# A change to a kernel

A Trainium2 kernel in raw Bass. Each change is traced through the code before it is run; then its result is given, and at the end why.

## The kernel

This version passes the check below. Parts that the changes do not touch are left out, as marked.

~~~python
from contextlib import ExitStack
import concourse.bass as bass
from concourse import mybir
ALU = mybir.AluOpType
ACT = mybir.ActivationFunctionType
F32 = mybir.dt.float32
BF16 = mybir.dt.bfloat16
I32 = mybir.dt.int32
U32 = mybir.dt.uint32
U16 = mybir.dt.uint16
# ... lines 11 to 17 stand in the diff
MASKED = -1e38
LOWEST = -1e37
# ... lines 20 to 30 stand in the diff
    NT, NB, NG, GP, RT = z["tiles"], z["blocks"], z["groups"], z["gp"], z["rec_tiles"]
    NH = NB + 1
    D = a["x"].shape[1]
    DE0 = a["edge64"].shape[2]
# ... lines 35 to 41 stand in the diff
    recs_pt = recs.rearrange("(p t) w -> p t w", t=RT)
    with ExitStack() as top:
        def sb(name, shape, dt=F32, ctx=top):
            return ctx.enter_context(nc.sbuf_tensor(name, shape, dt))
        def sem(name, ctx=top):
            return ctx.enter_context(nc.semaphore(name))
        banks = [top.enter_context(nc.psum_tensor(f"bank{i}", [P, 512], F32)) for i in range(8)]
        opened = sem("opened")
        def wait_alone(eng, *waits):
            waits = [(on, eng.to_reg(count)) for on, count in waits]
            eng.wait_ge(opened, 1)
            for on, count in waits:
                eng.wait_ge(on, count)
        iota = sb("iota", [P, P])
        lane = sb("lane", [P, 1])
        ident = sb("ident", [P, P])
        ones = sb("ones", [P, P])
        zeros_bf = sb("zeros_bf", [P, 512], BF16)
# ... lines 60 to 68 stand in the diff
        src_i = sb("src_i", [P, NT], I32, mid)
        place = sb("place", [P, NT, REC], I32, mid)
        s_all = sb("s_all", [P, NB, W0], F32, mid)
        with ExitStack() as ctx:
            dst_i = sb("dst_i", [P, NT], I32, ctx)
            hi_i = sb("hi_i", [P, NT], I32, ctx)
            hi_bf = sb("hi_bf", [P, NT], BF16, ctx)
# ... lines 76 to 82 stand in the diff
            gmin = sb("gmin", [P, GP], F32, ctx)
            gmax = sb("gmax", [P, GP], F32, ctx)
            blk_i = sb("blk_i", [P, GP], I32, ctx)
# ... lines 86 to 90 left out
            below = sb("below", [P, P], F32, ctx)
# ... lines 92 to 94 left out
            best = sb("best", [P, 2, NB], F32, ctx)
            lo = sb("lo", [P, NB], F32, ctx)
            cnt = sb("cnt", [P, NH], F32, ctx)
# ... lines 98 to 103 stand in the diff
            dve_done = sem("dve_done", ctx)
            blank_ready = sem("blank_ready", ctx)
# ... lines 106 to 113 stand in the diff
                sp.dma_start(dst_g[:], a["dst_groups"]).then_inc(idx_in, 16)
                sp.dma_start(dst_i[:], a["dst"]).then_inc(idx_in, 16)
                sp.dma_start(src_i[:], a["src"]).then_inc(idx_in, 16)
                sp.wait_ge(blank_ready, 1)
                for j in range(8):
                    sp.dma_start(recs_pt[:, j * (RT // 8):(j + 1) * (RT // 8), :], blank[:]).then_inc(blanked, 16)
                sp.wait_ge(blanked, 8 * 16)
            @block.gpsimd
            def _(pool):
# ... lines 123 to 136 stand in the diff
                def link(ins):
                    done[0] += 1
                    ins.then_inc(dve_done, 1)
                    dve.wait_ge(dve_done, done[0])
# ... lines 141 to 145 left out
                link(v.memset(ones[:], 1.0))
                link(v.memset(zeros_bf[:], 0.0))
# ... lines 148 to 154 stand in the diff
                link(v.tensor_copy(iota_h[:], iota_i[:, 0:NH]))
                link(v.tensor_scalar(ident[:], iota[:], lane[:, 0:1], None, ALU.is_equal))
                link(v.tensor_scalar(below[:], iota[:], lane[:, 0:1], None, ALU.is_gt))
                dve.wait_ge(idx_in, 3 * 16)
# ... lines 159 to 183 left out
                link(v.tensor_copy(a_end[:], cum[:, 0:NB]))
                link(v.tensor_tensor(cum[:, 0:NB], cum[:, 0:NB], cnt[:, 0:NB], ALU.subtract))
                link(v.tensor_copy(a_start[:], cum[:, 0:NB]))
# ... lines 187 to 193 stand in the diff
                base = done[0]
                with dve.Fori(0, NH) as h:
                    v.tensor_scalar(same[:], hi_bf[:], iota_h[:, bass.ds(h, 1)], None, ALU.is_equal).then_inc(dve_done, 1)
                    dve.wait_ge(dve_done, h * 2 + (base + 1))
# ... lines 198 to 205 stand in the diff
                link(v.tensor_scalar(cnt_i[:], cnt_i[:], shift, None, ALU.logical_shift_right))
# ... lines 207 to 215 stand in the diff
                    v.tensor_scalar(same[:], hi_bf[:], iota_h[:, bass.ds(h, 1)], None, ALU.is_equal).then_inc(dve_done, 1)
                    dve.wait_ge(dve_done, h * 3 + (base2 + 1))
                    v.tensor_tensor_scan(rank_h[:], same[:], same[:], first[:, bass.ds(h, 1)],
                                         ALU.add, ALU.max).then_inc(dve_done, 1)
                    wait_alone(dve, (dve_done, h * 3 + (base2 + 2)))
                    v.copy_predicated(rank[:], same[:].bitcast(U16), rank_h[:]).then_inc(dve_done, 1)
                    dve.wait_ge(dve_done, h * 3 + (base2 + 3))
# ... lines 223 to 231 stand in the diff
            with nc.semaphore("dbg") as dbg, nc.Block() as block:
                @block.sync
                def _(sp):
                    sp.dma_start(a["o_place"], place[:]).then_inc(dbg, 16)
# ... lines 236 to 242 left out
        with ExitStack() as ctx:
# ... lines 244 to 253 left out
            s_kept = sem("s_kept", ctx)
            block = ctx.enter_context(nc.Block())
            s_ps = banks[0]
            def span(eng, d):
                col = bass.ds(d, 1)
                lo = eng.value_load(a_start[0:1, col], min_val=0, max_val=NG * NB)
                hi = eng.value_load(a_end[0:1, col], min_val=1, max_val=NG * NB)
                skip = eng.value_load(a_skip[0:1, col], min_val=0, max_val=2 * int(FAR))
                return lo, hi, skip
# ... lines 263 to 275 left out
            def _(pool):
                with pool.Fori(0, NB) as d:
                    lo, hi, skip = span(pool, d)
                    with pool.Fori(lo, hi) as i:
                        for k in range(GA):
                            wait_alone(pool, (idx_ready[k], i + 1), (summed[k], i))
                            pool.indirect_dma_start(
                                out=rows[:, k, 0:D], out_offset=None, in_=a["x"],
                                in_offset=bass.IndirectOffsetOnAxis(ap=src_slot[k][:].bitcast(U32), axis=0),
                            ).then_inc(x_in[k], 16)
            @block.scalar
            def _(act):
                with act.Fori(0, NB) as d:
                    lo, hi, skip = span(act, d)
                    with act.Fori(lo, hi) as i:
# ... lines 291 to 298 stand in the diff
                v.tensor_scalar(nodes_here[:], iota[:], -float(P), None, ALU.add).then_inc(nodes_ready, 1)
                with dve.Fori(0, NB) as d:
                    lo, hi, skip = span(dve, d)
# ... lines 302 to 305 left out
                    with dve.Fori(lo, hi) as i:
                        for k in range(GA):
# ... lines 308 to 313 stand in the diff
                    lo, hi, skip = span(pe, d)
                    pe.wait_ge(s_kept, d)
                    nc.tensor.matmul(s_ps[:, 0:W0], zeros_bf[:, 0:P], zeros_bf[:, 0:W0], start=True, stop=False,
# ... lines 317 to 331 left out
        with ExitStack() as ctx:
# ... lines 333 to 337 left out
            row = {n: sb(f"row_{n}", [P, D], F32, ctx) for n in
# ... lines 339 to 343 left out
            b_mlp = sb("b_mlp", [P, 3, KC], F32, ctx)
            w_node = sb("w_node", [P, KC, D], F32, ctx)
# ... lines 346 to 352 stand in the diff
            u = sb("u", [P, D], F32, ctx)
            u2 = sb("u2", [P, D], F32, ctx)
# ... lines 355 to 367 left out
            dve_done = sem("dve_done2", ctx)
            f_in = [sem(f"f_in{k}", ctx) for k in range(GA)]
            y_ready = [sem(f"y_ready{k}", ctx) for k in range(GA)]
# ... lines 371 to 377 stand in the diff
            block = ctx.enter_context(nc.Block())
            STEPS = NT // GA
            assert PER >= 1
# ... lines 381 to 386 left out
            def _(sp):
# ... lines 388 to 398 left out
                    for n in range(3):
                        load(w_mlp[:, n, c, :], a[f"mlp_W{n}"][c * P:(c + 1) * P, :])
# ... lines 401 to 407 stand in the diff
                def load_x(d):
                    sp.wait_ge(nx["x1"], d)
                    sp.dma_start(x_blk[:], a["x"][bass.ds(d * P, P), :]).then_inc(nx["x"], 16)
                with sp.Fori(0, NB) as d:
# ... lines 412 to 440 stand in the diff
                        mm(banks[k][:, 0:D + 1], feats[:, k, :], w_edge[:], start=True, stop=False)
                        mm(banks[k][:, 0:D + 1], ones_bf[0:3, :], b_parts[0:3, :], start=False, stop=True).then_inc(y_ready[k], 1)
# ... lines 443 to 453 left out
                def turn(out, src, done):
                    for c in range(KC):
                        ins = nc.tensor.transpose(out[:, c * P:(c + 1) * P], src(c), ident[:])
                    ins.then_inc(nx[done], 1)
# ... lines 458 to 470 left out
                def back(d):
                    pe.wait_ge(nx["res2"], d + 1)
                    turn(ND, lambda c: h_t[:, c, :], "back")
# ... lines 474 to 476 left out
                def hidden(d):
                    pe.wait_ge(nx["x1t"], d + 1)
                    for c in range(KC):
                        ins = mm(ND[:, 0:D], x1_t[:, c, :], w_node[:, c, :], start=(c == 0), stop=(c == KC - 1))
                    ins.then_inc(nx["hid"], 1)
# ... lines 482 to 500 stand in the diff
                    act.wait_ge(nx["sps"], d)
                    s.copy(s_cur[:], s_all[:, bass.ds(d, 1), :].squeeze(1)).then_inc(nx["s"], 1)
# ... lines 503 to 509 left out
                def layer(n):
                    def fn(d):
                        act.wait_ge(nx[f"y{n}"], d + 1)
                        for m in range(KC):
                            ins = s.activation(y_t[:, m, :], YT[:, m * P:(m + 1) * P], ACT.Relu if n < 2 else ACT.Identity,
                                               bias=b_mlp[:, n, m:m + 1])
# ... lines 516 to 524 left out
                def deviation(*norms):
                    def fn(d):
                        for n in norms:
                            act.wait_ge(nx["var"], d * 3 + n + 1)
                            s.activation(std[:], mv[:, 1:2], ACT.Sqrt, bias=eps[n][:, 0:1]).then_inc(nx["std"], 1)
                    return fn
                skip = lambda d: None
# ... lines 532 to 541 stand in the diff
                v = nc.vector
                done = [0]
                def link(ins):
                    done[0] += 1
                    ins.then_inc(dve_done, 1)
                    dve.wait_ge(dve_done, done[0])
# ... lines 548 to 560 left out
                for n in range(3):
                    link(v.tensor_copy(part_bf[:], b_edge[:]))
                    link(v.tensor_copy(part_f[:], part_bf[:]))
                    link(v.tensor_tensor(b_edge[:], b_edge[:], part_f[:], ALU.subtract))
# ... lines 565 to 576 stand in the diff
                    count[0] += 1
                    ins.then_inc(nx["dve"], 1)
                    wait_alone(dve, (nx["dve"], d * NDV + count[0]))
# ... lines 580 to 606 left out
                def table(d):
# ... lines 608 to 616 left out
                    assert count[0] == NDV, count[0]
                skip = lambda d: None
# ... lines 619 to 628 stand in the diff
                def _(sp):
                    sp.dma_start(a["o_x1"], x1_all[:]).then_inc(dbg, 16)
                    sp.dma_start(a["o_p"], p_all[:]).then_inc(dbg, 16)
                    sp.dma_start(a["o_tab"], nodetab).then_inc(dbg, 16)
                    sp.dma_start(a["o_recs"], recs).then_inc(dbg, 16)
                    sp.dma_start(a["o_place"], place[:]).then_inc(dbg, 16)
# ... lines 635 to 822 stand in the diff
            y = sb("y", [P, D], F32, ctx)
# ... lines 824 to 858 left out
                    def step(ins):
                        count[0] += 1
                        ins.then_inc(step_done, 1)
                        wait_alone(dve, (step_done, d * NDV + count[0]))
# ... lines 863 to 881 left out
    more = z["tiles"] * P - n_edges
# ... lines 883 to 886 left out
    ins = dict(
        x=np.pad(f["x"], ((0, none + P - n_nodes), (0, 0))),
        src=lanes(f["src"]),
        dst=lanes(f["dst"]),
        dst_groups=groups.reshape(P, z["gp"], GA * P),
        edge64=np.ascontiguousarray(e64.reshape(z["tiles"], P, -1).transpose(1, 0, 2)),
# ... lines 893 to 905 left out
        ins[n] = f[f"L0_gnn_ln_{n}"].reshape(1, -1)
# ... lines 907 to 920 left out
~~~

## The check

Each version is built for the chip and then run in the instruction-level simulator with its race detector on. The run must end, and the outputs must be finite and agree with the reference within bounds. A version can fail by a data race, a semaphore race, a deadlock, NaN or inf, wrong values, a read of memory that it has not written, or a refusal by the build. The simulator fills memory that was never written with NaN and refuses most reads of bytes that still belong to an earlier tile.

## Change 1, to the kernel above

~~~diff
--- before.py
+++ after.py
@@ -11,7 +11,9 @@
 AX = mybir.AxisListType
 P = 128
 GA = 4
-GC = 8
+GC = 4
+TURN = 4
+GR = 2 * GA
 SLOPE = 0.2
 LN_EPS = 1e-6
 RES_EPS = 1e-5
@@ -20,11 +22,11 @@
 REC = 4
 def sizes(n_nodes, n_edges):
     tiles = -(-n_edges // P)
-    tiles = -(-tiles // GA) * GA
+    tiles = -(-tiles // GR) * GR
     blocks = -(-n_nodes // P)
     groups = tiles // GA
     buckets = blocks + 1
-    bucket_groups = tiles * P // (GC * P) + 1 + buckets
+    bucket_groups = -(-(tiles // GC + buckets + TURN) // (2 * TURN)) * 2 * TURN
     return dict(tiles=tiles, blocks=blocks, groups=groups, gp=-(-groups // P), rec_tiles=bucket_groups * GC)
 def build(nc, a, n_nodes, n_edges, debug=None):
     z = sizes(n_nodes, n_edges)
@@ -35,7 +37,8 @@
     W0 = D + DE0
     KC = D // P
     HW = D + 2
-    PER = NT // GA // NB
+    PER = NT // GR // NB * 2
+    NGC = RT // GC
     FAR = 4096.0
     nodetab = nc.dram_tensor("nodetab", [NB * P, HW], F32, kind="Internal").ap()
     recs = nc.dram_tensor("recs", [P * RT, REC], I32, kind="Internal").ap()
@@ -60,9 +63,9 @@
         a_start = sb("a_start", [P, NB], I32)
         a_end = sb("a_end", [P, NB], I32)
         a_skip = sb("a_skip", [P, NB], I32)
-        c_start = sb("c_start", [P, NH], I32)
-        c_end = sb("c_end", [P, NH], I32)
-        p_all = sb("p_all", [P, NB])
+        c_turns = sb("c_turns", [P, 2], I32)
+        c_block = sb("c_block", [P, NGC], I32)
+        p_all = sb("p_all", [P, NH])
         x1_all = sb("x1_all", [P, NB, D])
         mid = top.enter_context(ExitStack())
         dst_f = sb("dst_f", [P, NT], F32, mid)
@@ -76,7 +79,6 @@
             same = sb("same", [P, NT], BF16, ctx)
             rank_h = sb("rank_h", [P, NT], F32, ctx)
             rank = sb("rank", [P, NT], F32, ctx)
-            low_i = sb("low_i", [P, NT], I32, ctx)
             tot = sb("tot", [P, NH], F32, ctx)
             first = sb("first", [P, NH], F32, ctx)
             dst_g = sb("dst_g", [P, GP, GA * P], I32, ctx)
@@ -98,6 +100,12 @@
             cnt_i = sb("cnt_i", [P, NH], I32, ctx)
             cum = sb("cum", [P, NH], F32, ctx)
             zrow = sb("zrow", [P, NH], F32, ctx)
+            diag = sb("diag", [P, NH], F32, ctx)
+            end_col = sb("end_col", [P, 1], F32, ctx)
+            turns_i = sb("turns_i", [P, 1], I32, ctx)
+            gnum_c = sb("gnum_c", [P, NGC], F32, ctx)
+            gnum_ci = sb("gnum_ci", [P, NGC], I32, ctx)
+            past = sb("past", [P, NGC], F32, ctx)
             blank = sb("blank", [P, RT // 8, REC], I32, ctx)
             idx_in = sem("idx_in", ctx)
             iota_done = sem("iota_done", ctx)
@@ -106,8 +114,8 @@
             blanked = sem("blanked", ctx)
             cand_ready = sem("cand_ready", ctx)
             best_ready = sem("best_ready", ctx)
-            tot_ready = sem("tot_ready", ctx)
-            first_ready = sem("first_ready", ctx)
+            counts_ready = sem("counts_ready", ctx)
+            sums_ready = sem("sums_ready", ctx)
             block = ctx.enter_context(nc.Block())
             @block.sync
             def _(sp):
@@ -123,14 +131,17 @@
                 nc.gpsimd.iota(iota_i[:], pattern=[[1, P]], base=0, channel_multiplier=0).then_inc(iota_done, 1)
                 nc.gpsimd.iota(lane_i[:], pattern=[[1, 1]], base=0, channel_multiplier=1).then_inc(iota_done, 1)
                 nc.gpsimd.iota(gnum_i[:], pattern=[[1, GP]], base=0, channel_multiplier=GP).then_inc(iota_done, 1)
+                nc.gpsimd.iota(gnum_ci[:], pattern=[[1, NGC]], base=0, channel_multiplier=0).then_inc(iota_done, 1)
                 pool.wait_ge(cand_ready, 1)
                 nc.gpsimd.partition_all_reduce(best[:].rearrange("p a b -> p (a b)"), cand[:].rearrange("p a b -> p (a b)"),
                                                P, bass.bass_isa.ReduceOp.max).then_inc(best_ready, 1)
             @block.tensor
             def _(pe):
-                pe.wait_ge(tot_ready, 1)
+                pe.wait_ge(counts_ready, 1)
                 nc.tensor.matmul(banks[0][:, 0:NH], below[:], tot[:], start=True, stop=True)
-                nc.tensor.matmul(banks[1][:, 0:NH], ones[:], tot[:], start=True, stop=True).then_inc(first_ready, 1)
+                nc.tensor.matmul(banks[1][:, 0:NH], ones[:], tot[:], start=True, stop=True).then_inc(sums_ready, 1)
+                pe.wait_ge(counts_ready, 2)
+                nc.tensor.matmul(banks[2][:, 0:NGC], ones[0:NB, :], past[0:NB, :], start=True, stop=True).then_inc(sums_ready, 1)
             @block.vector
             def _(dve):
                 done = [0]
@@ -148,7 +159,7 @@
                 link(v.memset(zrow[:], 0.0))
                 link(v.memset(place[:], 0))
                 link(v.memset(rank[:], 1.0))
-                dve.wait_ge(iota_done, 3)
+                dve.wait_ge(iota_done, 4)
                 link(v.tensor_copy(iota[:], iota_i[:]))
                 link(v.tensor_copy(lane[:], lane_i[:]))
                 link(v.tensor_copy(gnum[:], gnum_i[:]))
@@ -187,7 +198,9 @@
                 link(v.tensor_tensor(lo[:], lo[:], cum[:, 0:NB], ALU.subtract))
                 link(v.tensor_scalar(a_skip[:], lo[:], FAR, None, ALU.add))
                 link(v.tensor_copy(dst_f[:], dst_i[:]))
-                link(v.tensor_copy(place[:, :, 1], dst_i[:]))
+                link(v.tensor_scalar(place[:, :, 1], dst_f[:], float(NB * P - 1), None, ALU.min))
+                v.memset(p_all[:], 0.0).then_inc(dve_done, 1)
+                done[0] += 1
                 link(v.tensor_scalar(hi_i[:], src_i[:], 7, None, ALU.logical_shift_right))
                 link(v.tensor_scalar(place[:, :, 0], src_i[:], P - 1, None, ALU.bitwise_and))
                 link(v.tensor_copy(hi_bf[:], hi_i[:]))
@@ -198,8 +211,8 @@
                     v.tensor_reduce(tot[:, bass.ds(h, 1)], same[:], AX.X, ALU.add).then_inc(dve_done, 1)
                     dve.wait_ge(dve_done, h * 2 + (base + 2))
                 done[0] = base + 2 * NH
-                v.memset(cnt[:], 0.0).then_inc(tot_ready, 1)
-                dve.wait_ge(first_ready, 1)
+                v.memset(cnt[:], 0.0).then_inc(counts_ready, 1)
+                dve.wait_ge(sums_ready, 1)
                 link(v.tensor_scalar(cnt[:], banks[1][:, 0:NH], float(GC * P - 1), None, ALU.add))
                 link(v.tensor_copy(cnt_i[:], cnt[:]))
                 shift = (GC * P).bit_length() - 1
@@ -207,9 +220,18 @@
                 link(v.tensor_copy(cnt[:], cnt_i[:]))
                 link(v.tensor_scalar(cnt[:], cnt[:], 1.0, None, ALU.max))
                 link(v.tensor_tensor_scan(cum[:], cnt[:], zrow[:], 0.0, ALU.add, ALU.add))
-                link(v.tensor_copy(c_end[:], cum[:]))
+                link(v.tensor_copy(gnum_c[:], gnum_ci[:]))
+                link(v.tensor_tensor(diag[:], ident[:, 0:NH], cum[:], ALU.mult))
+                link(v.tensor_reduce(end_col[:], diag[:], AX.X, ALU.add))
+                v.tensor_scalar(past[:], gnum_c[:], end_col[:, 0:1], None, ALU.is_ge).then_inc(counts_ready, 1)
+                dve.wait_ge(sums_ready, 2)
+                link(v.tensor_scalar(end_col[:], cum[:, NB - 1:NB], float(TURN - 1), None, ALU.add))
+                link(v.tensor_copy(turns_i[:], end_col[:]))
+                link(v.tensor_scalar(turns_i[:], turns_i[:], TURN.bit_length() - 1, None, ALU.logical_shift_right))
+                link(v.tensor_scalar(c_turns[:, 0:1], turns_i[:], 2, None, ALU.max))
+                link(v.tensor_scalar(c_turns[:, 1:2], c_turns[:, 0:1], 1, None, ALU.subtract))
+                link(v.tensor_copy(c_block[:], banks[2][:, 0:NGC]))
                 link(v.tensor_tensor(cum[:], cum[:], cnt[:], ALU.subtract))
-                link(v.tensor_copy(c_start[:], cum[:]))
                 link(v.scalar_tensor_tensor(first[:], cum[:], float(GC * P), banks[0][:, 0:NH], ALU.mult, ALU.add))
                 base2 = done[0]
                 with dve.Fori(0, NH) as h:
@@ -223,9 +245,9 @@
                 done[0] = base2 + 3 * NH
                 link(v.tensor_scalar(rank[:], rank[:], -1.0, None, ALU.add))
                 link(v.tensor_copy(hi_i[:], rank[:]))
-                link(v.tensor_scalar(low_i[:], hi_i[:], P - 1, None, ALU.bitwise_and))
+                link(v.tensor_scalar(dst_i[:], hi_i[:], P - 1, None, ALU.bitwise_and))
                 link(v.tensor_scalar(hi_i[:], hi_i[:], 7, None, ALU.logical_shift_right))
-                link(v.tensor_copy(rank[:], low_i[:]))
+                link(v.tensor_copy(rank[:], dst_i[:]))
                 link(v.tensor_copy(rank_h[:], hi_i[:]))
                 link(v.scalar_tensor_tensor(place[:, :, 3], rank[:], float(RT), rank_h[:], ALU.mult, ALU.add))
         if debug == "setup":
@@ -291,8 +313,6 @@
                         for k in range(GA):
                             act.wait_ge(x_in[k], i * 16)
                             nc.scalar.copy(src_slot[k][:], src_i[:, bass.ds(tile_of(i, skip, k), 1)]).then_inc(idx_ready[k], 1)
-                    act.wait_ge(summed[GA - 1], hi)
-                    nc.scalar.copy(s_all[:, bass.ds(d, 1), :], s_ps[:, 0:W0].unsqueeze(1)).then_inc(s_kept, 1)
             @block.vector
             def _(dve):
                 v = nc.vector
@@ -308,6 +328,8 @@
                             dve.wait_ge(summed[k], i)
                             v.tensor_scalar(hot[:, k, :], nodes_here[:], dst_f[:, bass.ds(tile_of(i, skip, k), 1)], None,
                                             ALU.is_equal).then_inc(hot_ready, 1)
+                    dve.wait_ge(summed[GA - 1], hi)
+                    v.tensor_copy(s_all[:, bass.ds(d, 1), :], s_ps[:, 0:W0].unsqueeze(1)).then_inc(s_kept, 1)
             @block.tensor
             def _(pe):
                 with pe.Fori(0, NB) as d:
@@ -346,7 +368,7 @@
             junk = sb("junk", [P, D], F32, ctx)
             feats = sb("feats", [P, GA, P], F32, ctx)
             relu_y = sb("relu_y", [P, GA, D], F32, ctx)
-            rec = [sb(f"rec{k}", [P, REC], I32, ctx) for k in range(GA)]
+            rec = [sb(f"rec{k}", [P, REC], I32, ctx) for k in range(GR)]
             x_blk = sb("x_blk", [P, D], F32, ctx)
             s_cur = sb("s_cur", [P, W0], F32, ctx)
             s_t = sb("s_t", [P, (KC + 1) * P], F32, ctx)
@@ -371,7 +393,7 @@
             relu_ready = [sem(f"relu_ready{k}", ctx) for k in range(GA)]
             rec_ready = [sem(f"rec_ready{k}", ctx) for k in range(GA)]
             logit_ready = [sem(f"logit_ready{k}", ctx) for k in range(GA)]
-            rec_out = [sem(f"rec_out{k}", ctx) for k in range(GA)]
+            rec_out = [sem(f"rec_out{k}", ctx) for k in range(GR)]
             nx = {n: sem("n_" + n, ctx) for n in (
                 "x", "s", "sps", "st", "agg", "h0", "h0ps", "h0t", "y0", "y1", "y2", "act0", "act1", "act2",
                 "res0", "res1", "res2", "back", "x1", "x1ps", "x1t", "hid", "tab", "tab_out", "dve", "p", "var", "std")}
@@ -401,7 +423,8 @@
                 load(w_msg[0:DE0, KC, :], a["W_message"][D:D + DE0, :])
                 for n in range(3):
                     load(b_mlp[:, n, :], a[f"mlp_b{n}"])
-                def edge_step(i):
+                def edge_step(t, j):
+                    i = t * 2 + j
                     for k in range(GA):
                         sp.wait_ge(y_ready[k], i)
                         sp.dma_start(feats[:, k, :], a["edge128"][:, bass.ds((i * GA + k) * P, P)]).then_inc(f_in[k], 16)
@@ -412,29 +435,31 @@
                     for j in range(PER):
                         if j == 0:
                             load_x(d)
-                        edge_step(d * PER + j)
+                        edge_step(d * (PER // 2) + j // 2, j % 2)
                     sp.wait_ge(nx["tab"], d + 1)
                     sp.dma_start(nodetab[bass.ds(d * P, P), :], tab[:]).then_inc(nx["tab_out"], 16)
-                with sp.Fori(NB * PER, STEPS) as i:
-                    edge_step(i)
+                with sp.Fori(NB * PER // 2, STEPS // 2) as t:
+                    edge_step(t, 0)
+                    edge_step(t, 1)
                 sp.wait_ge(nx["tab_out"], NB * 16)
             W_LOADS = 1 + 3 + 6 + 1 + KC * 5 + 1 + 3
             @block.gpsimd
             def _(pool):
-                with pool.Fori(0, STEPS) as i:
-                    for k in range(GA):
-                        wait_alone(pool, (logit_ready[k], i + 1))
+                with pool.Fori(0, STEPS // 2) as t:
+                    for r in range(GR):
+                        wait_alone(pool, (logit_ready[r % GA], t * 2 + (r // GA + 1)))
                         pool.indirect_dma_start(
-                            out=recs, out_offset=bass.IndirectOffsetOnAxis(ap=rec[k][:, 3:4].bitcast(U32), axis=0),
-                            in_=rec[k][:], in_offset=None).then_inc(rec_out[k], 16)
-                for k in range(GA):
-                    pool.wait_ge(rec_out[k], STEPS * 16)
+                            out=recs, out_offset=bass.IndirectOffsetOnAxis(ap=rec[r][:, 3:4].bitcast(U32), axis=0),
+                            in_=rec[r][:], in_offset=None).then_inc(rec_out[r], 16)
+                for r in range(GR):
+                    pool.wait_ge(rec_out[r], STEPS // 2 * 16)
             @block.tensor
             def _(pe):
                 pe.wait_ge(w_in, W_LOADS * 16)
                 pe.wait_ge(consts, 1)
                 mm = nc.tensor.matmul
-                def edge_step(i):
+                def edge_step(t, j):
+                    i = t * 2 + j
                     for k in range(GA):
                         pe.wait_ge(f_in[k], i * 16 + 16)
                         pe.wait_ge(logit_ready[k], i)
@@ -482,19 +507,21 @@
                 node = [turn_s, messages, first_layer, layer(1, "res0"), layer(2, "res1"), back, turn_x1, hidden]
                 with pe.Fori(0, NB) as d:
                     for j in range(PER):
-                        edge_step(d * PER + j)
+                        edge_step(d * (PER // 2) + j // 2, j % 2)
                         parts(node, j, d)
-                with pe.Fori(NB * PER, STEPS) as i:
-                    edge_step(i)
+                with pe.Fori(NB * PER // 2, STEPS // 2) as t:
+                    edge_step(t, 0)
+                    edge_step(t, 1)
             @block.scalar
             def _(act):
                 act.wait_ge(w_in, W_LOADS * 16)
                 act.wait_ge(consts, 1)
                 s = nc.scalar
-                def edge_step(i):
+                def edge_step(t, j):
+                    i = t * 2 + j
                     for k in range(GA):
-                        act.wait_ge(rec_out[k], i * 16)
-                        s.copy(rec[k][:], place[:, bass.ds(i * GA + k, 1), :].squeeze(1)).then_inc(rec_ready[k], 1)
+                        act.wait_ge(rec_out[j * GA + k], t * 16)
+                        s.copy(rec[j * GA + k][:], place[:, bass.ds(i * GA + k, 1), :].squeeze(1)).then_inc(rec_ready[k], 1)
                         act.wait_ge(y_ready[k], i + 1)
                         s.activation(relu_y[:, k, :], banks[k][:, 0:D], ACT.Relu, scale=1.0 - SLOPE).then_inc(relu_ready[k], 1)
                 def take_s(d):
@@ -532,10 +559,11 @@
                 node = [take_s, deviation(0), take_h0, layer(1), layer(2), deviation(1, 2), take_x1, skip, take_p]
                 with act.Fori(0, NB) as d:
                     for j in range(PER):
-                        edge_step(d * PER + j)
+                        edge_step(d * (PER // 2) + j // 2, j % 2)
                         parts(node, j, d)
-                with act.Fori(NB * PER, STEPS) as i:
-                    edge_step(i)
+                with act.Fori(NB * PER // 2, STEPS // 2) as t:
+                    edge_step(t, 0)
+                    edge_step(t, 1)
                 act.wait_ge(nx["p"], 2 * NB)
             @block.vector
             def _(dve):
@@ -565,12 +593,13 @@
                     link(v.tensor_scalar(rstd[:], lane[:, 0:1], float(n), None, ALU.is_equal))
                     link(v.scalar_tensor_tensor(b_parts[:], part_f[:], rstd[:, 0:1], b_parts[:], ALU.mult, ALU.add))
                 v.memset(junk[:], 0.0).then_inc(consts, 1)
-                def edge_step(i):
+                def edge_step(t, j):
+                    i = t * 2 + j
                     for k in range(GA):
                         dve.wait_ge(rec_ready[k], i + 1)
                         dve.wait_ge(relu_ready[k], i + 1)
                         v.tensor_tensor_reduce(relu_y[:, k, :], relu_y[:, k, :], row["a_edge"][:], 1.0, banks[k][:, D:D + 1],
-                                               ALU.mult, ALU.add, rec[k][:, 2:3].bitcast(F32)).then_inc(logit_ready[k], 1)
+                                               ALU.mult, ALU.add, rec[j * GA + k][:, 2:3].bitcast(F32)).then_inc(logit_ready[k], 1)
                 NDV = 18
                 count = [0]
                 def step(d, ins):
@@ -619,10 +648,11 @@
                 node = [skip, first_norm, residual(0), residual(1), residual(2), out_norms, skip, table]
                 with dve.Fori(0, NB) as d:
                     for j in range(PER):
-                        edge_step(d * PER + j)
+                        edge_step(d * (PER // 2) + j // 2, j % 2)
                         parts(node, j, d)
-                with dve.Fori(NB * PER, STEPS) as i:
-                    edge_step(i)
+                with dve.Fori(NB * PER // 2, STEPS // 2) as t:
+                    edge_step(t, 0)
+                    edge_step(t, 1)
         if debug == "edges":
             with nc.semaphore("dbg") as dbg, nc.Block() as block:
                 @block.sync
@@ -635,188 +665,201 @@
                     sp.wait_ge(dbg, 5*16)
             return
         mid.close()
-        o_all = sb("o_all", [P, NB, HW])
-        HALF = GC // 2
+        o_all = sb("o_all", [P, NH, HW])
         with ExitStack() as ctx:
             recs_sb = sb("recs_sb", [P, RT, REC], I32, ctx)
             lane_f = sb("lane_f", [P, RT], F32, ctx)
             nbr_all = sb("nbr_all", [P, RT], I32, ctx)
-            nbr = sb("nbr", [P, GC, HW], F32, ctx)
-            nbr_idx = [sb(f"nbr_idx{f}", [P, HALF], I32, ctx) for f in range(2)]
-            logit = [sb(f"logit{f}", [P, HALF], F32, ctx) for f in range(2)]
-            w = sb("w", [P, GC, P], F32, ctx)
-            p_row = sb("p_row", [P, P], F32, ctx)
-            p_diag = sb("p_diag", [P, P], F32, ctx)
-            m_diag = [sb(f"m_diag{f}", [P, P], F32, ctx) for f in range(2)]
-            top_new = sb("top_new", [P, 1], F32, ctx)
-            m = [sb(f"m{f}", [P, 1], F32, ctx) for f in range(2)]
-            fall = [sb(f"fall{f}", [P, 1], F32, ctx) for f in range(2)]
-            decay = [sb(f"decay{f}", [P, 1], F32, ctx) for f in range(2)]
-            acc = sb("acc", [P, HW], F32, ctx)
-            T_PS, M_PS, O_PS, P_PS = banks[0:2], banks[2:4], banks[4:6], banks[6]
+            nbr = sb("nbr", [P, TURN * GC, HW], F32, ctx)
+            nbr_idx = [sb(f"nbr_idx{u}", [P, GC], I32, ctx) for u in range(TURN)]
+            logit = [sb(f"logit{u}", [P, GC], F32, ctx) for u in range(TURN)]
+            off = sb("off", [P, TURN * GC, P], BF16, ctx)
+            iota_bf = sb("iota_bf", [P, P], BF16, ctx)
+            w = sb("w", [P, TURN * GC, P], F32, ctx)
+            m_diag = [sb(f"m_diag{u}", [P, P], F32, ctx) for u in range(2)]
+            m_all = sb("m_all", [P, NH], F32, ctx)
+            best = [sb(f"best{u}", [P, 1], F32, ctx) for u in range(TURN)]
+            m_new = [sb(f"m_new{u}", [P, 1], F32, ctx) for u in range(TURN)]
+            m_rest = [sb(f"m_rest{u}", [P, 1], F32, ctx) for u in range(TURN)]
+            decay = [sb(f"decay{u}", [P, 1], F32, ctx) for u in range(TURN)]
+            T_PS, M_PS, O_PS = banks[0:2], banks[2:4], banks[4:6]
             recs_in = sem("recs_in", ctx)
-            lanes_ready = sem("lanes_ready", ctx)
-            idx_in = [sem(f"idx_in{f}", ctx) for f in range(2)]
-            nbr_in = [sem(f"nbr_in{k}", ctx) for k in range(GC)]
-            used = [sem(f"used{k}", ctx) for k in range(GC)]
-            p_diag_ready = sem("p_diag_ready", ctx)
-            p_row_ps = sem("p_row_ps", ctx)
-            p_row_ready = sem("p_row_ready", ctx)
-            x_ready = sem("x_ready", ctx)
-            turned = [sem(f"turned{f}", ctx) for f in range(2)]
-            fall_ready = [sem(f"fall_ready{f}", ctx) for f in range(2)]
-            decay_ready = [sem(f"decay_ready{f}", ctx) for f in range(2)]
-            m_diag_ready = [sem(f"m_diag_ready{f}", ctx) for f in range(2)]
-            m_row = [sem(f"m_row{f}", ctx) for f in range(2)]
-            y_ready = [sem(f"yc_ready{f}", ctx) for f in range(2)]
-            w_ready = [sem(f"w_ready{f}", ctx) for f in range(2)]
-            added = [sem(f"added{f}", ctx) for f in range(2)]
-            acc_kept = sem("acc_kept", ctx)
-            dve_step = sem("dve_step", ctx)
-            max_ready = [sem(f"max_ready{f}", ctx) for f in range(2)]
-            reset = sem("reset", ctx)
+            split = sem("split", ctx)
+            idx_in = [sem(f"idx_in{u}", ctx) for u in range(TURN)]
+            nbr_in = [sem(f"nbr_in{k}", ctx) for k in range(TURN * GC)]
+            def sems(name):
+                return [sem(f"{name}{u}", ctx) for u in range(TURN)]
+            summed = sems("weighted")
+            logit_ready = sems("lg_ready")
+            x_ready = sems("x_ready")
+            turned = sems("turned")
+            max_steps = sems("max_steps")
+            m_row = sems("m_row")
+            decay_steps = sems("decay_steps")
+            below_ready = sems("below_ready")
+            w_ready = sems("w_ready")
+            added = sems("added")
             block = ctx.enter_context(nc.Block())
-            def span(eng, d):
-                col = bass.ds(d, 1)
-                lo = eng.value_load(c_start[0:1, col], min_val=0, max_val=RT // GC - 1)
-                hi = eng.value_load(c_end[0:1, col], min_val=1, max_val=RT // GC)
-                return lo, hi
-            def tile0(i):
-                return i.with_bounds(min_val=0, max_val=RT // GC - 1) * GC
+            BEST, NEW, REST, DIAG = (4, 1), (4, 2), (4, 3), (4, 4)
+            DECAY, KEPT = (2, 1), (2, 2)
+            def back(i, u, n):
+                return (i, u - n) if u >= n else (i - 1, u - n + TURN)
+            def wait_group(eng, sems, i, u, n=0, step=(1, 1)):
+                i, u = back(i, u, n)
+                eng.wait_ge(sems[u], i * step[0] + step[1])
+            def turns(eng, step):
+                n = eng.value_load(c_turns[0:1, 0:1], min_val=2, max_val=NGC // TURN)
+                last = eng.value_load(c_turns[0:1, 1:2], min_val=1, max_val=NGC // TURN)
+                for u in range(TURN):
+                    step(0, u, first=min(u, 2), ends=0)
+                with eng.Fori(1, n) as i:
+                    for u in range(TURN):
+                        step(i, u, first=2, ends=0)
+                for u in range(2):
+                    step(last, TURN + u, first=2, ends=u + 1)
+            def block_of(eng, i, u):
+                at = i.with_bounds(min_val=0, max_val=NGC // TURN - 1) if not isinstance(i, int) else i
+                return eng.value_load(c_block[0:1, bass.ds(at * TURN + u, 1)], min_val=0, max_val=NB)
+            def tile0(i, u):
+                at = i.with_bounds(min_val=0, max_val=NGC // TURN - 1) if not isinstance(i, int) else i
+                return at * (TURN * GC) + u * GC
             @block.sync
             def _(sp):
                 sp.dma_start(recs_sb[:], recs_pt).then_inc(recs_in, 16)
-                sp.wait_ge(lanes_ready, 2)
-                with sp.Fori(0, NB) as d:
-                    lo, hi = span(sp, d)
-                    with sp.Fori(lo, hi) as i:
-                        for f in range(2):
-                            for k in range(HALF):
-                                sp.wait_ge(nbr_in[f * HALF + k], i * 16)
-                            sp.dma_start(nbr_idx[f][:], nbr_all[:, bass.ds(tile0(i) + f * HALF, HALF)]).then_inc(idx_in[f], 16)
+                sp.wait_ge(split, 2)
+                n = sp.value_load(c_turns[0:1, 0:1], min_val=2, max_val=NGC // TURN)
+                with sp.Fori(0, n) as i:
+                    for u in range(TURN):
+                        for k in range(GC):
+                            sp.wait_ge(nbr_in[u * GC + k], i * 16)
+                        sp.dma_start(nbr_idx[u][:], nbr_all[:, bass.ds(tile0(i, u), GC)]).then_inc(idx_in[u], 16)
             @block.gpsimd
             def _(pool):
-                with pool.Fori(0, NB) as d:
-                    lo, hi = span(pool, d)
-                    with pool.Fori(lo, hi) as i:
+                n = pool.value_load(c_turns[0:1, 0:1], min_val=2, max_val=NGC // TURN)
+                with pool.Fori(0, n) as i:
+                    for u in range(TURN):
                         for k in range(GC):
-                            wait_alone(pool, (idx_in[k // HALF], i * 16 + 16), (used[k], i))
+                            wait_alone(pool, (idx_in[u], i * 16 + 16), (summed[u], i))
                             pool.indirect_dma_start(
-                                out=nbr[:, k, :], out_offset=None, in_=nodetab,
-                                in_offset=bass.IndirectOffsetOnAxis(
-                                    ap=nbr_idx[k // HALF][:, k % HALF:k % HALF + 1].bitcast(U32), axis=0),
-                            ).then_inc(nbr_in[k], 16)
+                                out=nbr[:, u * GC + k, :], out_offset=None, in_=nodetab,
+                                in_offset=bass.IndirectOffsetOnAxis(ap=nbr_idx[u][:, k:k + 1].bitcast(U32), axis=0),
+                            ).then_inc(nbr_in[u * GC + k], 16)
             @block.tensor
             def _(pe):
                 mm = nc.tensor.matmul
-                with pe.Fori(0, NB) as d:
-                    lo, hi = span(pe, d)
-                    pe.wait_ge(p_diag_ready, d + 1)
-                    mm(P_PS[:, 0:P], ones[:], p_diag[:], start=True, stop=True).then_inc(p_row_ps, 1)
-                    with pe.Fori(lo, hi) as i:
-                        for f in range(2):
-                            pe.wait_ge(x_ready, i * GC + (f + 1) * HALF)
-                            pe.wait_ge(fall_ready[f], i)
-                            for k in range(HALF):
-                                ins = nc.tensor.transpose(T_PS[f][:, k * P:(k + 1) * P], w[:, f * HALF + k, :], ident[:])
-                            ins.then_inc(turned[f], 1)
-                            pe.wait_ge(m_diag_ready[f], i + 1)
-                            mm(M_PS[f][:, 0:P], ones[:], m_diag[f][:], start=True, stop=True).then_inc(m_row[f], 1)
-                        for f in range(2):
-                            pe.wait_ge(w_ready[f], i + 1)
-                            pe.wait_ge(added[f], i)
-                            for k in range(HALF):
-                                mm(O_PS[f][:, 0:HW], w[:, f * HALF + k, :], nbr[:, f * HALF + k, :], start=(k == 0),
-                                   stop=(k == HALF - 1)).then_inc(used[f * HALF + k], 1)
+                def row(i, u):
+                    wait_group(pe, max_steps, i, u, step=DIAG)
+                    mm(M_PS[u % 2][:, 0:P], ones[:], m_diag[u % 2][:], start=True, stop=True).then_inc(m_row[u], 1)
+                def turn(i, u, first):
+                    wait_group(pe, x_ready, i, u)
+                    if first >= 2:
+                        wait_group(pe, max_steps, i, u, 2, BEST)
+                    for k in range(GC):
+                        ins = nc.tensor.transpose(T_PS[u % 2][:, k * P:(k + 1) * P], w[:, u * GC + k, :], ident[:])
+                    ins.then_inc(turned[u], 1)
+                def weigh(i, u, first):
+                    wait_group(pe, w_ready, i, u)
+                    if first >= 2:
+                        wait_group(pe, added, i, u, 2)
+                    for k in range(GC):
+                        ins = mm(O_PS[u % 2][:, 0:HW], w[:, u * GC + k, :], nbr[:, u * GC + k, :], start=(k == 0),
+                                 stop=(k == GC - 1))
+                    ins.then_inc(summed[u], 1)
+                def step(i, u, first, ends):
+                    if first >= 1 and ends < 2:
+                        row(*back(i, u, 1))
+                    if not ends:
+                        turn(i, u, 2 if not isinstance(i, int) else u)
+                    if first >= 1 and ends < 2:
+                        bi, bu = back(i, u, 1)
+                        weigh(bi, bu, 2 if not isinstance(i, int) else bu)
+                turns(pe, step)
             @block.scalar
             def _(act):
                 s = nc.scalar
-                with act.Fori(0, NB) as d:
-                    lo, hi = span(act, d)
-                    act.wait_ge(p_row_ps, d + 1)
-                    act.wait_ge(x_ready, lo * GC)
-                    s.copy(p_row[:], P_PS[:, 0:P]).then_inc(p_row_ready, 1)
-                    with act.Fori(lo, hi) as i:
-                        for f in range(2):
-                            act.wait_ge(fall_ready[f], i + 1)
-                            act.wait_ge(added[f], i)
-                            s.activation(decay[f][:], fall[f][:], ACT.Exp).then_inc(decay_ready[f], 1)
-                            act.wait_ge(y_ready[f], i + 1)
-                            half = w[:, f * HALF:(f + 1) * HALF, :]
-                            s.activation(half, half, ACT.Exp).then_inc(w_ready[f], 1)
-                    act.wait_ge(added[1], hi)
-                    s.copy(o_all[:, bass.ds(d, 1), :].squeeze(1), acc[:]).then_inc(acc_kept, 1)
+                def place_logits(i, u):
+                    wait_group(act, logit_ready, i, u)
+                    act.wait_ge(summed[u], i)
+                    for k in range(GC):
+                        ins = s.activation(w[:, u * GC + k, :], off[:, u * GC + k, :], ACT.Identity,
+                                           bias=logit[u][:, k:k + 1])
+                    ins.then_inc(x_ready[u], 1)
+                def decays(i, u):
+                    wait_group(act, max_steps, i, u, step=NEW)
+                    here = m_all[:, bass.ds(block_of(act, i, u), 1)]
+                    s.activation(decay[u][:], m_new[u][:], ACT.Exp, scale=-1.0, bias=here).then_inc(decay_steps[u], 1)
+                    wait_alone(act, (decay_steps[u], i * DECAY[0] + DECAY[1]))
+                    s.activation(here, m_new[u][:], ACT.Identity).then_inc(decay_steps[u], 1)
+                def weights(i, u):
+                    wait_group(act, below_ready, i, u)
+                    group = w[:, u * GC:(u + 1) * GC, :]
+                    s.activation(group, group, ACT.Exp).then_inc(w_ready[u], 1)
+                def step(i, u, first, ends):
+                    if not ends:
+                        place_logits(i, u)
+                    if first >= 1 and ends < 2:
+                        decays(*back(i, u, 1))
+                        weights(*back(i, u, 1))
+                turns(act, step)
             @block.vector
             def _(dve):
                 v = nc.vector
+                v.memset(m_all[:], LOWEST)
+                v.memset(o_all[:], 0.0)
+                v.tensor_copy(iota_bf[:], iota[:])
                 dve.wait_ge(recs_in, 16)
-                v.tensor_copy(lane_f[:], recs_sb[:, :, 0]).then_inc(lanes_ready, 1)
-                v.tensor_copy(nbr_all[:], recs_sb[:, :, 1]).then_inc(lanes_ready, 1)
-                dve.wait_ge(lanes_ready, 2)
-                NDV = 2 * (HALF + 2)
-                count = [0]
-                def step(i, ins):
-                    count[0] += 1
-                    ins.then_inc(dve_step, 1)
-                    dve.wait_ge(dve_step, i * NDV + count[0])
-                def logits(i, f):
-                    for k in range(f * HALF, (f + 1) * HALF):
-                        dve.wait_ge(used[k], i)
-                        ins = v.tensor_scalar(w[:, k, :], iota[:], lane_f[:, bass.ds(tile0(i) + k, 1)], MASKED,
-                                              ALU.not_equal, ALU.mult)
-                        if k < (f + 1) * HALF - 1:
-                            ins.then_inc(dve_step, 1)
-                            count[0] += 1
-                    step(i, ins)
-                    for k in range(f * HALF, (f + 1) * HALF):
-                        dve.wait_ge(nbr_in[k], i * 16 + 16)
-                    step(i, v.tensor_tensor(logit[f][:], recs_sb[:, bass.ds(tile0(i) + f * HALF, HALF), 2].bitcast(F32),
-                                            nbr[:, f * HALF:(f + 1) * HALF, D], ALU.add))
-                    for k in range(HALF):
-                        v.scalar_tensor_tensor(w[:, f * HALF + k, :], w[:, f * HALF + k, :], logit[f][:, k:k + 1], p_row[:],
-                                               ALU.add, ALU.add).then_inc(x_ready, 1)
-                def maximum(i, f):
-                    dve.wait_ge(turned[f], i + 1)
-                    step(i, v.tensor_reduce(top_new[:], T_PS[f][:, :], AX.X, ALU.max))
-                    other = m[1 - f]
-                    dve.wait_ge(decay_ready[f], i)
-                    v.tensor_tensor(other[:], top_new[:], m[f][:], ALU.max).then_inc(max_ready[f], 1)
-                    dve.wait_ge(max_ready[f], i + 1)
-                    v.tensor_tensor(fall[f][:], m[f][:], other[:], ALU.subtract).then_inc(fall_ready[f], 1)
-                    v.tensor_scalar(m_diag[f][:], ident[:], other[:, 0:1], None, ALU.mult).then_inc(m_diag_ready[f], 1)
-                def below_maximum(i, f):
-                    dve.wait_ge(m_row[f], i + 1)
-                    half = w[:, f * HALF:(f + 1) * HALF, :]
-                    v.tensor_tensor(half, half, M_PS[f][:, 0:P].unsqueeze(1).to_broadcast([P, HALF, P]),
-                                    ALU.subtract).then_inc(y_ready[f], 1)
-                def add(i, f):
-                    dve.wait_ge(used[f * HALF + HALF - 1], i + 1)
-                    dve.wait_ge(decay_ready[f], i + 1)
-                    if f:
-                        dve.wait_ge(added[0], i + 1)
-                    else:
-                        dve.wait_ge(added[1], i)
-                    v.scalar_tensor_tensor(acc[:], acc[:], decay[f][:, 0:1], O_PS[f][:, 0:HW], ALU.mult,
-                                           ALU.add).then_inc(added[f], 1)
-                with dve.Fori(0, NB) as d:
-                    lo, hi = span(dve, d)
-                    dve.wait_ge(acc_kept, d)
-                    dve.wait_ge(p_row_ps, d)
-                    v.memset(m[0][:], LOWEST).then_inc(reset, 1)
-                    v.memset(acc[:], 0.0).then_inc(reset, 1)
-                    v.tensor_scalar(p_diag[:], ident[:], p_all[:, bass.ds(d, 1)], None, ALU.mult).then_inc(p_diag_ready, 1)
-                    wait_alone(dve, (p_row_ready, d + 1), (reset, d * 2 + 2))
-                    with dve.Fori(lo, hi) as i:
-                        count[0] = 0
-                        logits(i, 0)
-                        maximum(i, 0)
-                        logits(i, 1)
-                        below_maximum(i, 0)
-                        maximum(i, 1)
-                        below_maximum(i, 1)
-                        add(i, 0)
-                        add(i, 1)
-                        assert count[0] == NDV, count[0]
+                v.tensor_copy(lane_f[:], recs_sb[:, :, 0]).then_inc(split, 1)
+                v.tensor_copy(nbr_all[:], recs_sb[:, :, 1]).then_inc(split, 1)
+                dve.wait_ge(split, 2)
+                def mask(i, u):
+                    dve.wait_ge(x_ready[u], i)
+                    for k in range(GC):
+                        v.tensor_scalar(off[:, u * GC + k, :], iota_bf[:], lane_f[:, bass.ds(tile0(i, u) + k, 1)], MASKED,
+                                        ALU.not_equal, ALU.mult)
+                def logits(i, u):
+                    for k in range(GC):
+                        dve.wait_ge(nbr_in[u * GC + k], (i + 1) * 16)
+                    v.tensor_tensor(logit[u][:], recs_sb[:, bass.ds(tile0(i, u), GC), 2].bitcast(F32),
+                                    nbr[:, u * GC:(u + 1) * GC, D], ALU.add).then_inc(logit_ready[u], 1)
+                def maximum(i, u, first):
+                    wait_group(dve, turned, i, u)
+                    v.tensor_reduce(best[u][:], T_PS[u % 2][:, :], AX.X, ALU.max).then_inc(max_steps[u], 1)
+                    d = block_of(dve, i, u)
+                    p_here = p_all[:, bass.ds(d, 1)]
+                    wait_group(dve, max_steps, i, u, step=BEST)
+                    if first:
+                        wait_group(dve, decay_steps, i, u, 1, KEPT)
+                    v.scalar_tensor_tensor(m_new[u][:], best[u][:], p_here, m_all[:, bass.ds(d, 1)], ALU.add,
+                                           ALU.max).then_inc(max_steps[u], 1)
+                    wait_group(dve, max_steps, i, u, step=NEW)
+                    v.tensor_tensor(m_rest[u][:], m_new[u][:], p_here, ALU.subtract).then_inc(max_steps[u], 1)
+                    wait_group(dve, max_steps, i, u, step=REST)
+                    v.tensor_scalar(m_diag[u % 2][:], ident[:], m_rest[u][:, 0:1], None, ALU.mult).then_inc(max_steps[u], 1)
+                def below(i, u):
+                    wait_group(dve, m_row, i, u)
+                    group = w[:, u * GC:(u + 1) * GC, :]
+                    v.tensor_tensor(group, group, M_PS[u % 2][:, 0:P].unsqueeze(1).to_broadcast([P, GC, P]),
+                                    ALU.subtract).then_inc(below_ready[u], 1)
+                def add(i, u, first):
+                    here = o_all[:, bass.ds(block_of(dve, i, u), 1), :].squeeze(1)
+                    wait_group(dve, summed, i, u)
+                    wait_group(dve, decay_steps, i, u, step=DECAY)
+                    if first:
+                        wait_group(dve, added, i, u, 1)
+                    v.scalar_tensor_tensor(here, here, decay[u][:, 0:1], O_PS[u % 2][:, 0:HW], ALU.mult,
+                                           ALU.add).then_inc(added[u], 1)
+                def step(i, u, first, ends):
+                    early = isinstance(i, int)
+                    if first >= 1 and ends < 2:
+                        maximum(*back(i, u, 1), first=not early or u > 1)
+                    if not ends:
+                        mask(i, u)
+                        logits(i, u)
+                    if first >= 1 and ends < 2:
+                        below(*back(i, u, 1))
+                    if first >= 2:
+                        add(*back(i, u, 2), first=not early or u > 2)
+                turns(dve, step)
         with ExitStack() as ctx:
             den = sb("den", [P, 1], F32, ctx)
             inv = sb("inv", [P, 1], F32, ctx)
~~~

### Trace

1. The hunks in order:
- Constants: GC goes 8 to 4, with TURN=4 and GR=8; tiles round to 8 and `bucket_groups` to a multiple of 8.
- `PER` and `NGC`; `c_turns`, `c_block` and a wider `p_all` replace `c_start`/`c_end`.
- Setup: `diag`, `end_col`, `past`, a fourth iota, a third matmul into bank 2, `counts_ready`/`sums_ready`, and `dst_i` in place of `low_i`.
- Node sums: the `s_all` copy moves from act to DVE.
- Edge phase: eight `rec` slots, step number `i = t*2+j`.
- Aggregation: one pipeline over groups (banks 0-5), with `m_all`, `o_all`, `off` and per-slot semaphores.

2. Sizes. Bucket groups need at most tiles/4 + buckets. NGC adds 4 and rounds to 8, so RT = 4·NGC divides by 8 for `blank`. The floor `max 2` on turns needs 8 groups, and NGC is at least 8. The largest index in `tile0 + k` is (NGC/4-1)·16+12+3 = RT-1. This closes.

3. Setup sums. `counts_ready` reaches 1 at `memset(cnt)` and 2 at `past`. PE waits 1, fires `sums_ready` 1 after two matmuls, waits 2, then fires 2. DVE overwrites `end_col` only after `wait_ge(sums_ready, 2)`, so `past` has read it. `diag` = ident·cum puts cum[p] on partition p; `past[p,g]` is g ≥ cum[p]; `ones[0:NB]` sums it to the block number, 0 to NB. `gnum_ci` is covered by the raised `iota_done` 4. The `p_all` memset counts in `done`, and the next `link` waits over it.

4. Could `dst_i` lose data by its reuse? `dst_f` is copied and linked first, and `place[:, :, 1]` comes from `dst_f`. The clamp at NB*P-1 matters because groups of bucket NB can now be gathered in the last turn; the row lies in `nodetab`. Their block number NB finds a column in `p_all` (zeroed), `m_all` and `o_all` (width NH).

5. The `s_all` copy. DVE waits `summed[GA-1] >= hi`, copies bank 0, and increments `s_kept`; PE waits `s_kept >= d` before the next start. The act lines lose only that wait; their `src_slot` reuse still waits `x_in[k] >= i*16`. Closed.

6. Edge phase. The old `rec_out[k] >= i*16` also held act back from `relu_y[:, k]` until DVE had finished step i-1. Now slot j*GA+k waits for t*16, two steps back. Does act overwrite `relu_y` early? Act still waits `y_ready[k] >= i+1`, and PE produces that only after `logit_ready[k] >= i`, which follows DVE's reduce of step i-1. Closed. For t=0, r=5: pool waits `logit_ready[1] >= 2`, the reduce of i=1 into `rec[5]`. STEPS is even because NT divides by 8. Whether PER ≥ 1 depends on graph sizes that are not printed.

7. Aggregation prologue and ends. For i=0: u=0 does mask and logits; u=1 adds maximum(0) with no KEPT wait; u=2 does maximum(1) waiting `decay_steps[0] >= 2`, and add(0) with no `added` wait; u=3 does add(1) waiting `added[0] >= 1`. In the loop i=1, u=0, `back` gives (0,3) and (0,2). Ends: TURN+0 gives maximum, row, weigh on (last,3) and add on (last,2); TURN+1 gives add on (last,3). Every group is finished once.

8. Deadlock at a middle group g. DVE runs max(g-1), mask/logits(g), below(g-1), add(g-2). Act runs place(g), decays(g-1), weights(g-1). PE runs row(g-1), turn(g), weigh(g-1). max(g-1) needs turn(g-1), one step earlier, and KEPT(g-2), one step earlier. turn(g) needs logits(g), which DVE issues before below(g-1); below needs row(g-1), which precedes turn(g). weigh(g-1) needs added(g-3), from DVE step g-1. add(g-2) needs weigh(g-2), from PE step g-1. Gathers need summed(g-4). No cycle.

9. Banks. T_PS of g waits BEST of g-2. O_PS of g waits `added` of g-2. M_PS has no direct wait against below(g-2), but row(g) waits DIAG(g), which DVE issues after below(g-2) and after waits on its own later semaphores. `m_diag[u%2]` is rewritten after below(g-2) waited `m_row`. The Trainium skill's rule is to guard PSUM by bank; each reuse has a chain.

10. SBUF reuse.
- `w`: place(i,u) waits `summed[u] >= i`; below waits `m_row` after max waited `turned`, so the transposes have read it.
- `off` and `logit`: mask waits `x_ready[u] >= i`.
- `nbr`: pool waits `summed[u]`, downstream of logits.
- `decay[u]`: act waits NEW(i,u); before that, DVE's add of slot u+1 waited on `added[u]` of trip i-1.
- `m_all`: act writes KEPT, DVE waits KEPT of the previous group, and act's next read waits NEW.

11. `off`, `m_all`, `o_all` and `iota_bf` are written with no increment of their own. Is the consumer ordered? For `off`, the later `logit_ready` tensor_tensor is on the same queue; the Trainium skill calls the VectorE queue strict FIFO, and normally the next op starts only when the pipe empties. It also warns that this drain does not make a same-engine read safe; `iota_bf`, however, is read after the `split` wait on two later ops, and `off` is read by act after a wait. That the later increment covers the earlier writes rests on in-order completion, which the skill does not state outright for VectorE. The four-instruction activations with one increment rest on the same.

12. Values. `off` is 0 or -1e38, in bf16 range; iota 0..127 is exact. m_new = max(best+p, m_all); w - (m_new - p) ≤ 0. Empty lanes: m_new = -1e37, exponent -9e37 gives 0, decay exp(0)=1. A first real edge gives decay exp(-1e37)=0. `m_diag` contains 0·-1e37 = 0, finite.

13. Semaphores: each of `max_steps`, `decay_steps`, `added`, `summed` has one incrementing engine. Each `nbr_in` and `idx_in` holds one DMA in flight, since sp waits `nbr_in >= i*16` before the next index load. ACT's bias `m_all[:, bass.ds(...)]` is a [P,1] operand, a form the skill allows.

14. No fault found. The riskiest access is act's read of `off` in `place_logits`, closed by `wait_group(act, logit_ready, i, u)` behind the same DVE queue; what remains open is unprinted sizes and that completion order. The forecast is a pass.

Verdict before the run: it passes the check (chance of passing: 73 in 100).

### Result

The version passed the check.

## Why change 1 passed

A near version was refused by the build:

~~~text
negative_wait: it waits on a semaphore against a negative constant, or a register that may be negative, for which a chip waits for ever: leave such a wait out: ['Activation_tmp_3058', 'Activation_tmp_3085', 'DVE_tmp_3699', 'DVE_tmp_3714', 'DVE_tmp_3718', 'DVE_tmp_3740']
~~~

From that version to this one (the hunks that bear on the fault; 2 others are left out):

~~~diff
--- before.py
+++ after.py
@@ -64,5 +64,5 @@
         a_end = sb("a_end", [P, NB], I32)
         a_skip = sb("a_skip", [P, NB], I32)
-        c_turns = sb("c_turns", [P, 1], I32)
+        c_turns = sb("c_turns", [P, 2], I32)
         c_block = sb("c_block", [P, NGC], I32)
         p_all = sb("p_all", [P, NH])
@@ -226,7 +227,8 @@
                 dve.wait_ge(sums_ready, 2)
                 link(v.tensor_scalar(end_col[:], cum[:, NB - 1:NB], float(TURN - 1), None, ALU.add))
-                link(v.tensor_copy(c_turns[:], end_col[:]))
-                link(v.tensor_scalar(c_turns[:], c_turns[:], TURN.bit_length() - 1, None, ALU.logical_shift_right))
-                link(v.tensor_scalar(c_turns[:], c_turns[:], 2, None, ALU.max))
+                link(v.tensor_copy(turns_i[:], end_col[:]))
+                link(v.tensor_scalar(turns_i[:], turns_i[:], TURN.bit_length() - 1, None, ALU.logical_shift_right))
+                link(v.tensor_scalar(c_turns[:, 0:1], turns_i[:], 2, None, ALU.max))
+                link(v.tensor_scalar(c_turns[:, 1:2], c_turns[:, 0:1], 1, None, ALU.subtract))
                 link(v.tensor_copy(c_block[:], banks[2][:, 0:NGC]))
                 link(v.tensor_tensor(cum[:], cum[:], cnt[:], ALU.subtract))
@@ -708,4 +710,5 @@
             def turns(eng, step):
                 n = eng.value_load(c_turns[0:1, 0:1], min_val=2, max_val=NGC // TURN)
+                last = eng.value_load(c_turns[0:1, 1:2], min_val=1, max_val=NGC // TURN)
                 for u in range(TURN):
                     step(0, u, first=min(u, 2), ends=0)
@@ -714,5 +717,5 @@
                         step(i, u, first=2, ends=0)
                 for u in range(2):
-                    step(n, u, first=2, ends=u + 1)
+                    step(last, TURN + u, first=2, ends=u + 1)
             def block_of(eng, i, u):
                 at = i.with_bounds(min_val=0, max_val=NGC // TURN - 1) if not isinstance(i, int) else i
~~~

The easiest place to break was the two closing steps of `turns`, where a register index reaches `back` and becomes part of a wait count. Here they run as `step(last, TURN + u, ...)`. For `last`, 4 and 5, `back` takes its branch `u >= n` and returns `(last, 3)` or `(last, 2)`, so each count is `last` times a step plus a positive constant, such as 4·last+1, 4·last+2 or 2·last+1.

The near version called `step(n, u, ...)`. `back` then gave `(n - 1, 3)` or `(n - 1, 2)`, and the counts became 4n-3 (BEST), 4n-2 (NEW), 4n-1 (REST) and 2n-1 (DECAY). The message refuses a wait on "a register that may be negative". Its six names likely are these: NEW and DECAY on Activation, and BEST, NEW, REST and DECAY on DVE, the repeated DECAY count sharing one register. PE's DIAG count, 4n, has no negative constant, and no PE name is listed.

The rule comes from the message. With n at least 2 the values would be positive, but the builder likely did not use that bound. The loop's own counts, such as 4i-3, are not listed, and that loop starts at the constant 1. The second column of `c_turns` supplies n-1 ready made, loaded with `min_val=1`.

On a chip. No chip run of this version is shown, and a pass in the simulator leaves that open.

The trace in hindsight. The forecast was right. Steps 7 and 8 decided it: they follow every group through prologue, loop and ends and find no cycle. Step 7 reads the ends as groups (last,3) and (last,2), which is right, but no step asks whether a wait count built from a register could be refused as negative, the fault of the near version. In step 9 a firmer chain exists for M_PS: `weigh` waits `w_ready`, which follows `below_ready`, before PE reaches `row` two groups later. The pass settles step 6's doubt about `PER`, which `assert PER >= 1` tests at the build, and settles step 11's in-order doubt for the simulator only.

To carry over. When a software pipeline's closing steps index semaphore waits through a runtime-loaded register, expand each wait count and check that it carries no negative constant, since the builder may refuse one even where the loaded value is large enough.
